# A change to a kernel

A Trainium2 kernel in raw Bass. Each change is traced through the code before it is run; then its result is given, and at the end why.

## The inputs

From the reference program:

~~~python
kernel_name = 'mk_flamingo_gated_d1_seqx_r4_4e4fe0'
~~~

The reference program's inputs, by name, type and shape:

~~~text
x: float32 [2, 1024, 256]
ctx_768: float32 [2, 64, 192]
g_xattn: float32 [1]
g_ffn: float32 [1]
L0_xattn_g_x: float32 [256]
L0_xattn_b_x: float32 [256]
L0_xattn_g_c: float32 [192]
L0_xattn_b_c: float32 [192]
L0_xattn_Wq: float32 [256, 1024]
L0_xattn_Wk: float32 [192, 1024]
L0_xattn_Wv: float32 [192, 1024]
L0_xattn_Wo: float32 [1024, 256]
L0_ffn_router_w: float32 [256, 8]
L0_ffn_router_b: float32 [8]
L0_ffn_w1: float32 [8, 256, 512]
L0_ffn_b1: float32 [8, 512]
L0_ffn_w2: float32 [8, 512, 256]
L0_ffn_b2: float32 [8, 256]
L0_ffn_sw1: float32 [2, 256, 512]
L0_ffn_sb1: float32 [2, 512]
L0_ffn_sw2: float32 [2, 512, 256]
L0_ffn_sb2: float32 [2, 256]
~~~

## The kernel

This version passes the check below. Parts that the changes do not touch are left out, as marked.

~~~python
import numpy as np
import concourse.bass as bass
from concourse import mybir
from contextlib import ExitStack
F32 = mybir.dt.float32
F32R = mybir.dt.float32r
I32 = mybir.dt.int32
U32 = mybir.dt.uint32
ALU = mybir.AluOpType
ACT = mybir.ActivationFunctionType
AX = mybir.AxisListType
P = 128
BATCH, SEQ, D = 2, 1024, 256
TOK = BATCH * SEQ
NT = TOK // P
TPB = SEQ // P
KD = D // P
H, DH, CTX, CDIM = 16, 64, 64, 192
NPAIR = H // 2
HJ = H * CTX
KC, CK = 2, CDIM // 2
E, S, HID = 8, 2, 512
HC = HID // P
SHC = S * HC
TOPK = 2
# ... lines 26 to 31 left out
SUB = 256
TPS = SUB // P
NSUB = TOK // SUB
EARLY = 6
PAIRS = SHC // 2
BANK = 512
INNER = H * DH
EPS = 1e-5
SCALE = 1.0 / np.sqrt(DH)
BIAS_ROWS = E + S
GROUPS = ((0, 4), (4, 8), (8, NT))
RANK_TILES = NT // 2
RANKED = (slice(0, RANK_TILES), slice(RANK_TILES, NT))
LEAD = 4
GROUP_OUT = 4
NAME_TILES = (E - 1) * NT + SLOT_TILES
NAME = 3
IN_FLIGHT = 4
# ... lines 50 to 55 stand in the diff
    st = ExitStack()
    with st:
        def sb(name, shape, dt=F32):
            return st.enter_context(nc.sbuf_tensor(name, shape, dt))
        def sem(name):
            return st.enter_context(nc.semaphore(name))
        psum = st.enter_context(nc.psum_tensor("psum", [P, 8 * BANK], F32))
        bank = [psum[:, i * BANK:(i + 1) * BANK] for i in range(8)]
# ... lines 64 to 67 left out
        HT_WORDS, W_WORDS, SW_WORDS = SHC * SUB, E * HC * D, S * KD * HID
        AT_X = 0
        AT_COLS = AT_X + NT * D
        AT_Y = AT_COLS + 2 * KD * SUB
        AT_YT = AT_Y + 2 * KC * INNER
        AT_W = AT_YT + KD * TOK
        AT_SW = AT_W + 2 * W_WORDS
        AT_STEP = AT_SW + 4 * SW_WORDS
# ... lines 76 to 82 left out
        def at_words(name, shape, word, dt=F32):
            return nc.alloc_sbuf_tensor_at(name, shape, dt, offset=origin + 4 * word)
# ... lines 85 to 90 left out
        A_WORDS = BATCH * KD * HJ
        A = split("A", [P, BATCH, KD, HJ], AT_W, AT_W + A_WORDS)
        VW = split("VW", [P, BATCH, NPAIR, D], AT_W + 2 * A_WORDS, AT_W + 3 * A_WORDS)
# ... lines 94 to 102 left out
        wk_sb = at_words("wk_sb", [P, KC, INNER], AT_Y)
        wv_sb = at_words("wv_sb", [P, KC, INNER], AT_Y + KC * INNER)
# ... lines 105 to 110 stand in the diff
                got.append(at_words(name, shape, word, dt))
                word += int(np.prod(shape[1:]))
                word = -(-word // 8) * 8
            return got, word
        (ctx_sb, cn, cnT, kbd, wqT), end = row_of(AT_W + 2 * A_WORDS, [
# ... lines 116 to 126 stand in the diff
        (vec_rows, cvec_rows, b2_rows, st1, ones, before, iota_e_i, iota_tile_i, iota_slot_i,
         iota_e, iota_tile, iota_slot, oh, chosen, run_a0, run_a1, run_b0, run_b1, run_e0, run_e1, full_tile, tiles_e,  tot, place, picked, pos_f, passed,
         emap_f, first_row, unused, two_u, ends_s, moved, moved_f, val, idx, prob, dif, ex, den, mv1, ve1, ra, rq, rb, r1, mx, sm, rinv, lg, v8, i8), end = row_of(scratch, [
# ... lines 130 to 140 left out
             ("tot", [P, NT, E], F32), ("place", [P, NT, E], F32), ("picked", [P, TOPK, NT, E], F32),
             ("pos_f", [P, TOPK, NT], F32), ("passed", [P, SLOT_TILES, E - 1], F32), ("emap_f", [P, SLOT_TILES], F32), ("first_row", [P, E], F32), ("unused", [P, 2, E], F32), ("two_u", [P, E], F32), ("ends_s", [P, E], F32),
             ("moved", [P, SLOT_TILES, E - 1], F32), ("moved_f", [P, SLOT_TILES], F32),
             ("val", [P, NT, TOPK], F32), ("idx", [P, NT, TOPK], F32), ("prob", [P, TOPK, NT], F32),
# ... lines 145 to 151 stand in the diff
        def shared_buffers(name, cols_at, stage_at):
            return (split(name + "_cols", [P, TPS, KD, P], cols_at, cols_at + KD * SUB),
                    at_words(name + "_stage", [P, 2, 2, SUB], stage_at),
                    split(name + "_hT", [P, SHC, SUB], stage_at + 4 * SUB, stage_at + 4 * SUB + HT_WORDS))
        early = shared_buffers("early", AT_COLS, AT_STEP)
        SUB_WORDS = 2 * KD * SUB + 4 * SUB + 2 * HT_WORDS
        late = shared_buffers("late", AT_W + W_WORDS, AT_W + W_WORDS + 2 * KD * SUB)
# ... lines 159 to 178 left out
        ident = sb("ident", [P, P])
        vec_col, cvec_col = sb("vec_col", [P, NVEC]), sb("cvec_col", [CK, NCVEC])
        sb1_col = vec_col[:, 0:SHC]
        gx_col, bx_col = (vec_col[:, SHC + i * KD:SHC + (i + 1) * KD] for i in range(2))
# ... lines 183 to 189 stand in the diff
        tg = sb("tg", [P, 2])
        half_tg = sb("half_tg", [P, 1])
        minus_half = sb("minus_half", [P, NT])
        eps_col, warm = sb("eps_col", [P, 1]), sb("warm", [P, 1])
# ... lines 194 to 205 left out
        ld_ctx, ld_cvec, ld_v, ld_o, ld_small, ld_gate, ld_b2, rows_moved = (
            sem(n) for n in ("ld_ctx", "ld_cvec", "ld_v", "ld_o", "ld_small", "ld_gate", "ld_b2", "rows_moved"))
        NK = 2
        ld_k = [sem(f"ld_k{i}") for i in range(NK)]
        NX, NQ = 4, 2
        ld_q = [sem(f"ld_q{i}") for i in range(NQ)]
        ld_x = [sem(f"ld_x{i}") for i in range(NX)]
        ld_sw, ld_w1, ld_w2 = (sem(n) for n in ("ld_sw", "ld_w1", "ld_w2"))
        consts, consts_a, counters, zeros_ready, names_filled, rows_zeroed, b2_hi, b2_ready = (
            sem(n) for n in ("consts", "consts_a", "counters", "zeros_ready", "names_filled", "rows_zeroed", "b2_hi",
                             "b2_ready"))
        cmv_ready, cve_ready, crc_ready, cn_ready, cnt_psum, cnt_ready = (
            sem(n) for n in ("cmv_ready", "cve_ready", "crc_ready", "cn_ready", "cnt_psum", "cnt_ready"))
        kv_zeroed, cvec_psum, cvec_ready, vec_psum, vec_ready, kv_psum, kv_ready, wqt_psum, wqt_ready = (
            sem(n) for n in ("kv_zeroed", "cvec_psum", "cvec_ready", "vec_psum", "vec_ready", "kv_psum", "kv_ready",
                             "wqt_psum", "wqt_ready"))
        wqt_act = sem("wqt_act")
        fold_psum, fold_hi, fold_lo, vw_psum, vw_hi, vw_lo = (
            sem(n) for n in ("fold_psum", "fold_hi", "fold_lo", "vw_psum", "vw_hi", "vw_lo"))
        st1_ready, mv1_ready, r1_step, r1_ready, tg_ready, htg_ready = (
            sem(n) for n in ("st1_ready", "mv1_ready", "r1_step", "r1_ready", "tg_ready", "htg_ready"))
        z_ready, zt_psum, xn_raw_ready, xn_hi_ready, xn_ready, s_psum, max_ready, sub_ready, exp_ready = (
            sem(n) for n in ("z_ready", "zt_psum", "xn_raw_ready", "xn_hi_ready", "xn_ready", "s_psum", "max_ready",
                             "sub_ready", "exp_ready"))
        half_ready, sum_ready, rcp_ready, p_ready, pt_psum, pt_hi_ready, pt_lo_ready, o_psum = (
            sem(n) for n in ("half_ready", "sum_ready", "rcp_ready", "p_ready", "pt_psum", "pt_hi_ready", "pt_lo_ready",
                             "o_psum"))
# ... lines 233 to 240 stand in the diff
        route, chosen_ready, count_psum, dif_ready, ex_ready, pos_ready, routed_all = (
            sem(n) for n in ("route", "chosen_ready", "count_psum", "dif_ready", "ex_ready", "pos_ready", "routed_all"))
        first_pair_used = sem("first_pair_used")
        cols_hi, cols_ready, comb_step, cur_ready, sh_psum, sh_raw, sh_hi, sh_lo, acc_psum, acc_free = (
            sem(n) for n in ("cols_hi", "cols_ready", "comb_step", "cur_ready", "sh_psum", "sh_raw",
                             "sh_hi", "sh_lo", "acc_psum", "acc_free"))
        names_ready, weights_kept, scattered = sem("names_ready"), sem("weights_kept"), sem("scattered")
        pair_summed, summed = sem("pair_summed"), sem("summed")
        table_loaded = [sem(f"table_loaded{i}") for i in range(IN_FLIGHT)]
        got = [sem(f"got{i}") for i in range(NT // GROUP_OUT)]
        xsl_loaded = [sem(f"xsl_loaded{i}") for i in range(2)]
        xsl2_loaded = [sem(f"xsl2_loaded{i}") for i in range(2)]
        half_used, sw_moved = (sem(n) for n in ("half_used", "sw_moved"))
        w1_moved = sem("w1_moved")
        xt_psum, xt_hi, xt_lo, b1_ready, h_psum, h_ready, ht_psum, ht_raw, ht_hi, ht_lo, ye_psum, ye_ready = (
            sem(n) for n in ("xt_psum", "xt_hi", "xt_lo", "b1_ready", "h_psum", "h_ready", "ht_psum", "ht_raw", "ht_hi",
                             "ht_lo", "ye_psum", "ye_ready"))
        y_stored = [sem(f"y_stored{i}") for i in range(2)]
        bias_psum = sem("bias_psum")
        out_ready, out_stored = sem("out_ready"), sem("out_stored")
# ... lines 261 to 266 left out
        def at(t):
            return bass.ds(t, 1)
        def peeled(t):
            return isinstance(t, int)
        STEPS = range(-LEAD, NT + 3)
        LOOP0, LOOP1 = LEAD, NT - LEAD
        ROWS_FIRST = (NT - 2, NT - 1, NT)
        TOGETHER = 4
        WQ_BANK, K_BANKS, VEC_BANK = 1, (5, 6), 7
# ... lines 276 to 284 left out
        def attention(eng, step, before={}):
            for i in range(STEPS.start, LOOP0):
                if i in before:
                    before[i]()
# ... lines 289 to 299 stand in the diff
        W1_HI = {1: (0, 1, 2), 2: (3, 4, 5), 3: (6, 7)}
        W2_HI = {3: (1,), 4: (2, 3, 4, 5), 5: (6, 7)}
# ... lines 302 to 324 left out
        def routed(eng, step, double, before={}):
# ... lines 326 to 339 left out
        ACC, LAST_ACC = 6, 2
# ... lines 341 to 347 left out
        def _(sp):
            sp.dma_start(ctx_sb[:, :], ctx.rearrange("b j c -> (b j) c")).then_inc(ld_ctx, 16)
            sp.dma_start(cvec_rows[KC:2 * KC, :], b_c.rearrange("(k p) -> k p", p=CK)).then_inc(ld_cvec, 16)
# ... lines 351 to 363 left out
                         sw1.rearrange("s (k p) n -> p s k n", p=P)).then_inc(ld_sw, 16)
            sp.dma_start(sw_raw[:, SW_WORDS:].rearrange("p (m n) -> p m n", m=SHC),
# ... lines 366 to 374 stand in the diff
            sp.wait_ge(zeros_ready, 3)
            sp.dma_start(names.rearrange("(p j) c -> p j c", p=P), no_names[:, :, :]).then_inc(names_filled, 16)
            def move_rows():
                sp.wait_ge(b2_ready, 1)
                sp.wait_ge(counters, 6)
                for b in range(BLOCKS):
                    for n in range(COPIES):
                        first = b * GAP + n * BIAS_ROWS
                        sp.dma_start(bias_rows[first:first + BIAS_ROWS, :].bitcast(F32),
                                     b2_split[n * GAP:n * GAP + BIAS_ROWS, :].bitcast(F32)).then_inc(rows_moved, 16)
            def keep_y(t):
                sp.wait_ge(y_ready, t + 1)
                sp.dma_start(y_row_tiles[t], ybuf[:, t % 2, :]).then_inc(y_kept[t % 2], 16)
# ... lines 388 to 398 left out
            sp.wait_ge(pos_ready, TOPK * len(RANKED))
            sp.wait_ge(names_filled, 16)
            sp.dma_start(w2_raw[:, :, :, :], w2.rearrange("e (m p) n -> p e m n", p=P)).then_inc(ld_w2, 16)
            sp.wait_ge(scattered, 16 * TOPK * NT)
# ... lines 403 to 438 left out
        def _(pool):
# ... lines 440 to 467 left out
            def twice_first(n_group):
                first, end = GROUPS[n_group]
                g, n = slice(first, end), n_group * 6
                pool.wait_ge(mv1_ready, end)
                nc.gpsimd.tensor_scalar(ve1[:, g], mv1[:, g, 1], EPS, None, ALU.add).then_inc(r1_step, 1)
# ... lines 473 to 476 left out
            def twice_last(n_group):
                first, end = GROUPS[n_group]
# ... lines 479 to 482 left out
                nc.gpsimd.tensor_scalar(rq[:, g], rq[:, g], EPS, None, ALU.add).then_inc(r1_step, 1)
# ... lines 484 to 490 left out
            def beside_last():
# ... lines 492 to 498 stand in the diff
                        pool.wait_ge(mv2_ready, i)
                        nc.gpsimd.tensor_tensor(ve2[:, q:q + 1], mv2[:, q, 1:2], eps_col[:, :], ALU.add).then_inc(ve2_ready, 1)
# ... lines 501 to 564 left out
            def gather(s):
# ... lines 566 to 578 left out
                into, loaded = (xsl3, xsl2_loaded) if d == 0 else (xsl2, xsl2_loaded) if wide(d) else (xsl, xsl_loaded)
# ... lines 580 to 623 left out
        def _(act):
# ... lines 625 to 638 left out
            def blocks(dst, n, src, scale):
                act.wait_ge(kv_psum, n + 1)
                g = n % 2
                src = src[:, :].rearrange("p (c b j) -> p c b j", c=NPAIR // 2, b=BATCH)
                for a in range(2):
                    rows = slice(a * DH, (a + 1) * DH)
                    nc.scalar.activation(dst[rows, g * 4:(g + 1) * 4, :, a * CTX:(a + 1) * CTX], src[rows],
                                         ACT.Copy, scale=float(scale)).then_inc(kv_ready, 1)
# ... lines 647 to 655 left out
            nc.scalar.activation(vec_col[:, :], bank[VEC_BANK][:, 0:NVEC], ACT.Copy).then_inc(vec_ready, 1)
# ... lines 657 to 668 left out
            def values_out(pieces):
                for n in pieces:
                    b, c = VW_ORDER[n]
                    act.wait_ge(vw_psum, n + 1)
                    nc.scalar.activation(VW[0][:, b, c:c + 2, :],
                                         bank[VW_BANKS[n]].rearrange("p (c n) -> p c n", c=2),
                                         ACT.Copy).then_inc(vw_hi, 1)
# ... lines 676 to 682 stand in the diff
                        act.wait_ge(sub_ready, i + 2)
                        nc.scalar.activation(Eb[q][:, :, :], Eb[q][:, :, :], ACT.Exp).then_inc(exp_ready, 1)
# ... lines 685 to 701 left out
                if has(i + 3):
# ... lines 703 to 705 left out
                    for k in range(KD):
                        last = nc.scalar.activation(xn_raw[:, q, k, :], bank[0][:, k * P:(k + 1) * P], ACT.Identity,
                                                    bias=bx_col[:, k:k + 1], scale=gx_col[:, k:k + 1])
# ... lines 709 to 728 stand in the diff
                    act.wait_ge(ld_sw, 32)
                    piece = bass.ds((i - LOOP0) * SW_PIECE, SW_PIECE)
                    nc.scalar.activation(sw_s[0][:, piece], sw_raw[:, piece], ACT.Copy).then_inc(sw_hi_ready, 1)
# ... lines 732 to 734 left out
            def w1_copy(e):
                if e == 0:
                    act.wait_ge(ld_w1, 16)
                nc.scalar.activation(w1_s[0][:, e, :, :], w1_raw[:, e, :, :], ACT.Copy).then_inc(w1_hi_ready, 1)
            W2_FREE = {1: 0, 2: 0, 3: 0, 4: 0, 5: 2, 6: 4, 7: 6, 0: 6}
            def w2_copy(e):
# ... lines 741 to 744 left out
                nc.scalar.activation(w2_s[0][:, e, :, :], w2_raw[:, e, :, :], ACT.Copy).then_inc(w2_hi_ready, 1)
            def activations(j, buffers):
                _, stage, _ = buffers
# ... lines 748 to 751 left out
            def activations_kept(c, j, buffers):
                _, stage, (hT_h, _) = buffers
                act.wait_ge(sh_raw, c * PAIRS + (j + 1))
                nc.scalar.activation(hT_h[:, 2 * j:2 * j + 2, :], stage[:, j % 2, :, :], ACT.Copy).then_inc(sh_hi, 1)
            def shared(c, buffers, pairs=range(PAIRS), copies=(), ahead=None):
                for j in pairs:
                    act.wait_ge(sh_psum, c * PAIRS + (j + 1))
                    if j == PAIRS - 1 and ahead and c > 1:
                        ahead()
                    if not (peeled(c) and (c in (0, LAST) and j < 2)):
                        act.wait_ge(sh_lo, c * PAIRS + (j - 1))
                    activations(j, buffers)
                    activations_kept(c, j, buffers)
                    if j == PAIRS - 1 and ahead and c == 1:
                        ahead()
                    if c == 1:
                        due = copies if j == PAIRS - 1 else ()
                    else:
                        due = copies[2:] if j == PAIRS - 1 else copies[j:j + 1] if j < 2 else ()
                    for copy in due:
                        copy()
# ... lines 773 to 787 left out
            def first_columns():
                act.wait_ge(yt_ready, TPS)
                act.wait_ge(names_filled, 16)
                columns(0, early)
# ... lines 792 to 798 stand in the diff
            warm_gelu()
            def copies(c):
                return ([lambda e=e: w1_copy(e) for e in W1_HI.get(c, ())]
                        + [lambda e=e: w2_copy(e) for e in W2_HI.get(c, ())])
# ... lines 803 to 809 left out
            def output(s, par):
                act.wait_ge(ye_psum, s + 1)
                if not peeled(s) or s >= 2:
                    act.wait_ge(y_stored[par], tiles_before(s, par))
                nc.scalar.activation(ysl[:, par, :], bank[6 + par][:, 0:D], ACT.Identity,
                                     scale=table[:, at(s), 2:3].rearrange("p a c -> p (a c)")).then_inc(ye_ready, 1)
# ... lines 816 to 819 left out
            def step(s, par):
                if s + 1 == DOUBLE0:
                    turned_wide(s + 1, 0)
                elif s + 1 < SLOT_TILES:
                    if s != SINGLE1:
                        turned(s + 1, 1 - par)
                else:
                    act.wait_ge(h_psum, SLOT_TILES)
                    columns(EARLY, late)
                if s == SINGLE1 + 1:
                    output(s - 3, 0)
                    output(s - 2, 1)
                elif s >= 2 and s != SINGLE1:
                    output(s - 2, par)
                act.wait_ge(ht_psum, s + 1 if s < DOUBLE0 else s + 1 - 2 * DOUBLES)
                act.wait_ge(b1_ready, s + 1)
                if s >= 1:
                    act.wait_ge(ht_lo, s)
                for m in range(HC):
                    last = nc.scalar.activation(hr[:, m, :], bank[4 + par][:, m * P:(m + 1) * P], ACT.Gelu,
                                                bias=b1_cur[:, par, m:m + 1])
                last.then_inc(ht_raw, 1)
                act.wait_ge(ht_raw, s + 1)
                if s == SINGLE1:
                    act.wait_ge(half_used, 2 * DOUBLES)
                nc.scalar.activation(hr_hi[:, par, :, :], hr[:, :, :], ACT.Copy).then_inc(ht_hi, 1)
            def double(d, par, s, j):
# ... lines 847 to 853 left out
                def kept(h):
# ... lines 855 to 885 left out
        def _(pe):
# ... lines 887 to 922 left out
            nc.tensor.transpose(bank[VEC_BANK][:, 0:NVEC], vec_rows[:, :], ident[0:NVEC, 0:NVEC]).then_inc(vec_psum, 1)
# ... lines 924 to 945 left out
            def values():
                pe.wait_ge(ld_o, 16)
                for n, (b, c0) in enumerate(VW_ORDER):
                    if n == 0:
                        pe.wait_ge(kv_ready, 6)
                    if VW_BANKS[n] == 0:
                        pe.wait_ge(xn_raw_ready, 2)
# ... lines 953 to 956 left out
                    for u in range(2):
                        last = nc.tensor.matmul(bank[VW_BANKS[n]][:, u * D:(u + 1) * D],
                                                vbd[:, c0 + u, b, :], wo_sb[:, c0 + u, :], start=True, stop=True)
# ... lines 960 to 966 stand in the diff
                        for c in range(NPAIR):
# ... lines 968 to 971 left out
                            if c == NPAIR // 2 and (fixed is None or i >= 2):
                                pe.wait_ge(yt_ready, i - 1)
                            last = nc.tensor.transpose(bank[6 + c // 4][:, (c % 4) * P:(c % 4 + 1) * P],
                                                       Eb[par][:, 2 * c:2 * c + 2, :].rearrange("p h j -> p (h j)"), ident[:, :])
                            if c % 4 == 3:
                                last.then_inc(pt_psum, 1)
# ... lines 978 to 985 stand in the diff
                            last = nc.tensor.transpose(bank[0][:, k * P:(k + 1) * P], zbuf[:, q, k * P:(k + 1) * P], ident[:, :])
                        last.then_inc(zt_psum, 1)
                def scores_ahead(halves=range(2)):
                    if has(i + 2):
# ... lines 990 to 1021 left out
                if fixed == NT - 2:
                    first_counts()
# ... lines 1024 to 1041 stand in the diff
                    for p_part, v_part in parts:
                        for c in range(NPAIR):
                            last = nc.tensor.matmul(bank[1][:, 0:D], p_part[:, c, :],
                                                    v_part[:, at(b), c, :].rearrange("p b n -> p (b n)"),
                                                    start=start and n == 0, stop=stop and n == NPAIR - 1)
                            n += 1
                    return last
                if has(i):
# ... lines 1050 to 1056 stand in the diff
                if fixed == NT:
                    hidden_first(4)
                    project_first(0, range(1))
                if has(i - 1):
                    pe.wait_ge(y_ready, i)
                    for k in range(KD):
                        last = nc.tensor.transpose(bank[7][:, k * P:(k + 1) * P], ybuf[:, q, k * P:(k + 1) * P], ident[:, :])
# ... lines 1064 to 1072 stand in the diff
                for j, us in parts or [(j, range(2)) for j in pairs]:
                    if (not peeled(c) or c >= 1) and 0 in us:
                        pe.wait_ge(sh_raw, (c - 1) * PAIRS + (j + 1))
# ... lines 1076 to 1092 left out
            def projection(buffers, acc):
# ... lines 1094 to 1105 left out
                def add_bias(turn, slot):
                    pe.wait_ge(cur_ready, turn_of(turn) + 1)
# ... lines 1108 to 1111 left out
            def project(c, buffers, with_bias=True, with_later=False, acc=ACC, bias=None, ahead=None):
                products, hT_h, hT_l, add_bias = projection(buffers, acc)
                turn, slot = bias or (c, 0)
                if acc == ACC:
                    pe.wait_ge(acc_free, c * TPS + TPS)
                for j in range(PAIRS):
                    if j == PAIRS - 1 and ahead:
                        ahead()
                    pe.wait_ge(sh_hi, c * PAIRS + (j + 1))
# ... lines 1121 to 1125 left out
                    if j >= 1:
                        pe.wait_ge(sh_lo, c * PAIRS + j)
                        products(j - 1, hT_l, sw2_s[0:1])
                pe.wait_ge(sh_lo, c * PAIRS + PAIRS)
# ... lines 1130 to 1151 left out
            def project_first_rest(j, tiles):
                pe.wait_ge(sh_lo, j + 1)
                products(j, hT_l, sw2_s[0:1], tiles=tiles)
            products, hT_h, hT_l, _ = projection(early, ACC)
# ... lines 1156 to 1161 stand in the diff
            for j in range(2, PAIRS):
                pe.wait_ge(sh_lo, j + 1)
                products(j, hT_l, sw2_s[0:1], stop=(j == PAIRS - 1))
# ... lines 1165 to 1175 left out
            def turn(s, par):
# ... lines 1177 to 1244 left out
            def step(s, par):
                pe.wait_ge(xt_lo, s + 1)
                if s < DOUBLE0:
                    if s >= 2:
                        pe.wait_ge(h_ready, s - 1)
                elif s < SINGLE1 + 2:
                    pe.wait_ge(ht_raw, s - 3)
                else:
                    pe.wait_ge(h_ready, s - 1 - 2 * DOUBLES)
                n, e = 0, expert(s)
                for x_part, w_part in ((xsT_hi, w1_s[0]), (xsT_hi, w1_s[1]), (xsT_lo, w1_s[0])):
                    for k in range(KD):
                        last = nc.tensor.matmul(bank[2 + par][:, :], x_part[:, k, :],
                                                w_part[:, at(e), k, :].rearrange("p e n -> p (e n)"),
                                                start=(n == 0), stop=(n == 3 * KD - 1))
                        n += 1
                last.then_inc(h_psum, 1)
                if s + 1 < SLOT_TILES:
                    fetch(s + 1, entry(s + 1))
                    if s + 1 == DOUBLE0:
                        turn_wide(xsl3, xsl2_loaded, 16, s + 1, 0)
                    else:
                        turn(s + 1, 1 - par)
                if s == SINGLE1 + 1:
                    give_wide(s - 3, 1)
                elif s >= 2 and s != SINGLE1:
                    if s == 2:
                        pe.wait_ge(w2_ready, E)
                        pe.wait_ge(acc_free, EARLY * TPS + 2)
                    give(s - 2, par, s - 2)
                if s < 2:
                    left_of_last_early(s)
                pe.wait_ge(h_ready, s + 1 if s < DOUBLE0 else s + 1 - 2 * DOUBLES)
                if s >= 2:
                    pe.wait_ge(ht_raw, s - 1)
                for m in range(HC):
                    last = nc.tensor.transpose(bank[4 + par][:, m * P:(m + 1) * P], hs[:, m * P:(m + 1) * P], ident[:, :])
                last.then_inc(ht_psum, 1)
# ... lines 1283 to 1320 left out
            pe.wait_ge(sh_raw, EARLY * PAIRS)
# ... lines 1322 to 1329 left out
            project(EARLY, late)
            pe.wait_ge(sh_raw, LAST * PAIRS + TPS)
            project(LAST, final, acc=LAST_ACC, bias=(EARLY, 1))
        @block.vector
# ... lines 1334 to 1339 stand in the diff
            nc.vector.bn_aggr(mvc[:, :], stc[:, :]).then_inc(cmv_ready, 1)
            dve.wait_ge(crc_ready, 1)
# ... lines 1342 to 1344 left out
            def rank_tables():
# ... lines 1346 to 1348 left out
                dve.wait_ge(cnt_psum, KC)
                nc.vector.tensor_scalar(cnT[0:CK, 1, :], bank[CN_BANKS[1]][0:CK, 0:P], gc_col[:, 1:2], bc_col[:, 1:2],
                                        ALU.mult, ALU.add).then_inc(cnt_ready, 1)
# ... lines 1352 to 1370 left out
            for n in WQ_DVE:
                dve.wait_ge(wqt_psum, n + 1)
                src = bank[WQ_BANK + n].rearrange("p (c k n) -> p c k n", c=2, k=KD)
                nc.vector.tensor_copy(wqT[:, n * 2:(n + 1) * 2, :, :], src).then_inc(wqt_ready, 1)
# ... lines 1375 to 1388 left out
            def values_rest(pieces):
                for n in pieces:
# ... lines 1391 to 1393 left out
                    nc.vector.tensor_tensor(VW[1][:, b, c:c + 2, :], bank[VW_BANKS[n]].rearrange("p (c n) -> p c n", c=2),
                                            VW[0][:, b, c:c + 2, :].bitcast(F32), ALU.subtract).then_inc(vw_lo, 1)
            def small_things():
                dve.wait_ge(ld_b2, (2 + 2 * COPIES) * 16)
                nc.vector.tensor_copy(b2_split[:, :], b2_rows[:, :]).then_inc(b2_hi, 1)
                dve.wait_ge(b2_hi, 1)
                r = slice(2 * GAP, 3 * GAP)
                nc.vector.tensor_tensor(b2_split[r, :], b2_rows[r, :], b2_split[r, :].bitcast(F32), ALU.subtract
                                        ).then_inc(b2_ready, 1)
# ... lines 1403 to 1409 stand in the diff
                    if has(i - 1):
                        dve.wait_ge(r2_ready, i)
                        if fixed is None or i >= 3:
                            dve.wait_ge(yt_psum, i - 2)
                            dve.wait_ge(y_kept[q], tiles_before(i - 1, q))
                        row = xs_all[:, at(i - 1), :].rearrange("p a d -> p (a d)")
                        nc.vector.tensor_scalar(ybuf[:, q, :], row, mv2[:, q, 0:1], r2[:, q:q + 1], ALU.subtract, ALU.mult
                                                ).then_inc(y_ready, 1)
                def maximum():
                    if has(i + 2):
# ... lines 1420 to 1433 stand in the diff
                    if fixed == LOOP0 - 1:
                        dve.wait_ge(r1_ready, len(GROUPS))
                    if fixed is None or i >= -2:
# ... lines 1437 to 1451 left out
                if has(i):
                    dve.wait_ge(pt_psum, i * 2 + 2)
                    dve.wait_ge(pt_hi_ready, i + 1)
                    nc.vector.tensor_tensor(pt_lo[:, :, :], psum[:, 6 * BANK:8 * BANK].rearrange("p (c n) -> p c n", c=NPAIR),
                                            pt_hi[:, :, :].bitcast(F32), ALU.subtract).then_inc(pt_lo_ready, 1)
# ... lines 1457 to 1464 left out
                if has(i + 1):
                    alone()
                    dve.wait_ge(half_ready, i + 2)
                    nc.vector.tensor_reduce(sm[:, q, :], half_sum[:, :, :], AX.X, ALU.add).then_inc(sum_ready, 1)
                    dve.wait_ge(sum_ready, i + 2)
                    nc.vector.reciprocal(rinv[:, q, :], sm[:, q, :]).then_inc(rcp_ready, 1)
# ... lines 1471 to 1473 left out
                if not turn and fixed not in ROWS_FIRST:
# ... lines 1475 to 1498 stand in the diff
            def link(ins):
# ... lines 1500 to 1507 left out
            def hidden_rest(c, j, buffers):
                _, stage, (hT_h, hT_l) = buffers
                dve.wait_ge(sh_hi, c * PAIRS + (j + 1))
# ... lines 1511 to 1513 left out
            def choose(n):
# ... lines 1515 to 1521 stand in the diff
                                                 idx[:, g, k].unsqueeze(2).broadcast_to([P, RANK_TILES, E]), ALU.is_equal))
                nc.vector.tensor_tensor(chosen[:, g, :], oh[:, 0, g, :], oh[:, 1, g, :], ALU.add).then_inc(chosen_ready, 1)
            def weigh(n):
# ... lines 1525 to 1529 left out
                if n == 0:
                    dve.wait_ge(names_ready, 2 * TOPK)
# ... lines 1532 to 1569 left out
            def bias_weights(c, *later):
                tiles = [comb[:, bass.ds(b * TPS, TPS), :] for b in (c, *later)]
# ... lines 1572 to 1596 left out
            def add_later(c):
                dve.wait_ge(bias_psum, c - DELAY + 1)
                for t in range(TPS):
                    row = xs_all[:, at((c - DELAY) * TPS + t), :].rearrange("p a d -> p (a d)")
                    nc.vector.scalar_tensor_tensor(row, bank[1][:, t * D:(t + 1) * D], half_tg[:, 0:1], row, ALU.mult,
# ... lines 1602 to 1607 stand in the diff
            dve.wait_ge(htg_ready, 1)
            for t in range(TPS):
# ... lines 1610 to 1717 left out
            def step(s, par):
                if s != SINGLE1:
                    bias_and_hidden(s, par)
                if s + 1 < SLOT_TILES:
                    fetch(s + 1, entry(s + 1))
                    if s + 1 == DOUBLE0:
                        turned_wide(s + 1, 0)
                    else:
                        turned(s + 1, 1 - par)
                if s >= 1 and s != SINGLE1:
                    hidden_left(s - 1, 1 - par)
                if s == DOUBLE0 - 3:
                    dve.wait_ge(sw_moved, 16)
                    dve.wait_ge(ht_psum, 1)
                    dve.wait_ge(w1_ready, E)
                    fetch(2, entry(tile_of(0)))
                    move_weights(0, 0)
                    move_weights(0, 1)
                if s == DOUBLE0 - 2:
                    fetch(3, entry(tile_of(1)))
                    move_weights(1, 0)
                if s == DOUBLE0 - 1:
                    move_weights(1, 1)
                if s + 1 == SLOT_TILES:
                    columns_rest(EARLY, late)
# ... lines 1743 to 1819 left out
~~~

## The check

Each version is built for the chip and then run in the instruction-level simulator with its race detector on. The run must end, and the outputs must be finite and agree with the reference within bounds. A version can fail by a data race, a semaphore race, a deadlock, NaN or inf, wrong values, a read of memory that it has not written, or a refusal by the build. The simulator fills memory that was never written with NaN and refuses most reads of bytes that still belong to an earlier tile. The race detector takes semaphore waits and drains, with what follows from them, as order. Queue order serves between TensorE's matmuls and transposes, except in the row-tile case below; on another engine it does not order a compute instruction's write after an earlier compute instruction's read, whatever the distance. It also counts as data races, when nothing orders them, two engines on one PSUM bank and 32-partition quadrant, reads included; two matmuls from different row tiles of one tiling mode into one bank and quadrant; and two Pool instructions in which different Q7 cores both read or both write the same 16 partitions, the cores being counted from each operand's start partition. A wait on an engine's compute instruction covers its earlier compute instructions. Most reads of SBUF or PSUM bytes last written under another tensor's name are refused, padding included.

## Change 1, to the kernel above

~~~diff
--- before.py
+++ after.py
@@ -50,6 +50,7 @@
 BACK = 4
 COPIES = 3
 GAP = 32
+GATED = P // GAP
 BLOCKS = P // GAP
 def build(nc, x, ctx, g_xattn, g_ffn, g_x, b_x, g_c, b_c, Wq, Wk, Wv, Wo,
           router_w, router_b, w1, b1, w2, b2, sw1, sb1, sw2, sb2, out):
@@ -105,6 +106,9 @@
         wq_sb = at_words("wq_sb", [P, KD, INNER], AT_YT)
         wo_sb = at_words("wo_sb", [P, NPAIR, D], AT_YT + KD * INNER)
         b2_split = at_words("b2_split", [COPIES * GAP, D], AT_Y, F32R)
+        yTb = at_words("yTb", [P, GATED, KD, P], AT_Y + D)
+        gate_cols = at_words("gate_cols", [P, P], AT_Y + D + GATED * KD * P)
+        assert D + (GATED * KD + 1) * P <= KC * INNER
         def row_of(word, specs):
             got = []
             for name, shape, dt in specs:
@@ -116,11 +120,11 @@
             ("ctx_sb", [P, CDIM], F32), ("cn", [P, CDIM], F32), ("cnT", [P, KC, P], F32),
             ("kbd", [P, NPAIR, BATCH, P], F32), ("wqT", [P, NPAIR, KD, P], F32)])
         assert end <= AT_W + 4 * A_WORDS
-        (Eb0, Eb1, half_sum, zbuf, xn_raw, xn_hi, xn_lo, pt_hi, pt_lo, ybuf, yTb, vbd), scratch = row_of(AT_STEP, [
+        (Eb0, Eb1, half_sum, zbuf, xn_raw, xn_hi, xn_lo, pt_hi, pt_lo, ybuf, vbd), scratch = row_of(AT_STEP, [
             ("Eb0", [P, H, CTX], F32), ("Eb1", [P, H, CTX], F32), ("half_sum", [P, H, CTX // 2], F32),
             ("zbuf", [P, 2, D], F32), ("xn_raw", [P, 2, KD, P], F32), ("xn_hi", [P, 2, KD, P], F32R),
             ("xn_lo", [P, 2, KD, P], F32R), ("pt_hi", [P, NPAIR, P], F32R), ("pt_lo", [P, NPAIR, P], F32R),
-            ("ybuf", [P, 2, D], F32), ("yTb", [P, 2, KD, P], F32), ("vbd", [P, NPAIR, BATCH, P], F32)])
+            ("ybuf", [P, 2, D], F32), ("vbd", [P, NPAIR, BATCH, P], F32)])
         Eb = (Eb0, Eb1)
         NVEC, NCVEC = SHC + 2 * KD + E * HC, 2 * KC
         PADT, PADE = RANK_TILES // 2, E // 2
@@ -145,7 +149,7 @@
              ("dif", [P, NT], F32), ("ex", [P, NT], F32), ("den", [P, NT], F32),
              ("mv1", [P, NT, 2], F32), ("ve1", [P, NT], F32), ("ra", [P, NT], F32), ("rq", [P, NT], F32),
              ("rb", [P, NT], F32), ("r1", [P, NT], F32), ("mx", [P, 2, H], F32), ("sm", [P, 2, H], F32),
-             ("rinv", [P, 2, H], F32), ("lg", [P, 2, E], F32), ("v8", [P, 2, 8], F32), ("i8", [P, 2, 8], U32)])
+             ("rinv", [P, 2, H], F32), ("lg", [P, GATED, E], F32), ("v8", [P, GATED, 8], F32), ("i8", [P, GATED, 8], U32)])
         assert AT_W2 <= scratch and end <= END, (scratch, end, END)
         run_t, run_e = ((run_a0, run_a1), (run_b0, run_b1)), (run_e0, run_e1)
         ohp = picked
@@ -183,7 +187,7 @@
         gc_col, bc_col = (cvec_col[:, i * KC:(i + 1) * KC] for i in range(2))
         b1_col = vec_col[:, NVEC - E * HC:]
         b1_cur = sb("b1_cur", [P, 2, HC])
-        rw_sb = sb("rw_sb", [P, KD, E])
+        rw_sb = sb("rw_sb", [P, KD, GAP])
         rb_bc = sb("rb_bc", [P, E])
         bias_rows = sb("bias_rows", [P, D], F32R)
         gate = sb("gate", [P, 2])
@@ -233,8 +237,9 @@
         x1_ready, st2_ready, mv2_ready, ve2_ready, r2_ready, y_ready = (
             sem(n) for n in ("x1_ready", "st2_ready", "mv2_ready", "ve2_ready", "r2_ready", "y_ready"))
         y_kept = [sem(f"y_kept{i}") for i in range(2)]
-        yt_psum, yt_ready, l_psum, l_ready, val_ready, idx_ready, top_kept = (
-            sem(n) for n in ("yt_psum", "yt_ready", "l_psum", "l_ready", "val_ready", "idx_ready", "top_kept"))
+        yt_psum, yt_ready, gates_psum, gates_kept, l_psum, l_ready, val_ready, idx_ready, top_kept = (
+            sem(n) for n in ("yt_psum", "yt_ready", "gates_psum", "gates_kept", "l_psum", "l_ready", "val_ready",
+                             "idx_ready", "top_kept"))
         sw_hi_ready, sw_ready, w1_hi_ready, w1_ready, w2_hi_ready, w2_ready = (
             sem(n) for n in ("sw_hi_ready", "sw_ready", "w1_hi_ready", "w1_ready", "w2_hi_ready", "w2_ready"))
         tables_ready, rank_read, runs_ready = sem("tables_ready"), sem("rank_read"), sem("runs_ready")
@@ -289,11 +294,30 @@
                 step(i, i % 2, lambda t: 0 <= t < NT, i)
             with eng.Fori(0, (LOOP1 - LOOP0) // TOGETHER) as j:
                 for u in range(TOGETHER):
-                    step(LOOP0 + u + j * TOGETHER, u % 2, lambda t: True, None, u == 0)
+                    step(LOOP0 + u + j * TOGETHER, u % 2, lambda t: True, None, u == 0, u, j)
             for i in range(LOOP1, STEPS.stop):
                 if i in before:
                     before[i]()
                 step(i, i % 2, lambda t: 0 <= t < NT, i)
+        LATE_GATES = {LOOP1 + 1: (2, LOOP1 - 4, GATED), LOOP1 + 3: (3, LOOP1, 2), LOOP1 + 5: (4, LOOP1 + 2, 2)}
+        LAST_GATES = len(LATE_GATES) + 1
+        assert LOOP0 == TOGETHER == GATED and LOOP1 == LOOP0 + 2 * TOGETHER and NT == LOOP1 + 4
+        def gated(i, fixed, u, j):
+            return (j, i - 5, GATED) if u == 1 else LATE_GATES.get(fixed)
+        def slot(t, u):
+            return t % GATED if peeled(t) else (u - 1) % GATED
+        def lower(n):
+            return 0 if peeled(n) and n == LAST_GATES else 6
+        def turned_to(n):
+            return (0, P) if peeled(n) and n > 2 else (1, D)
+        def topped(i, fixed, u, j):
+            if fixed is None:
+                return (j, i - u - LOOP0 + 2 * (u - 2), 2 * (u - 2), u == 3) if u >= 2 else None
+            for step_of, (n, first, tiles) in LATE_GATES.items():
+                if n < LAST_GATES and 1 <= fixed - step_of <= tiles // 2:
+                    m = 2 * (fixed - step_of - 1)
+                    return n, first + m, m, m + 2 == tiles
+            return None
         SW_PIECES = LOOP1 - LOOP0
         SW_PIECE = 2 * SW_WORDS // SW_PIECES
         SPLIT = 2
@@ -366,9 +390,9 @@
                          sw2.rearrange("s (m p) n -> p (s m) n", p=P)).then_inc(ld_sw, 16)
             sp.dma_start(gate[:, 0:1], g_xattn.partition_broadcast(P)).then_inc(ld_gate, 16)
             sp.dma_start(gate[:, 1:2], g_ffn.partition_broadcast(P)).then_inc(ld_gate, 16)
-            sp.dma_start(rw_sb[:, :, :], router_w.rearrange("(k p) e -> p k e", p=P)).then_inc(ld_b2, 16)
             sp.dma_start(rb_bc[:, :], router_b.partition_broadcast(P)).then_inc(ld_b2, 16)
-            sp.wait_ge(rows_zeroed, 1)
+            sp.wait_ge(rows_zeroed, 2)
+            sp.dma_start(rw_sb[:, :, 0:E], router_w.rearrange("(k p) e -> p k e", p=P)).then_inc(ld_b2, 16)
             for n in range(COPIES):
                 sp.dma_start(b2_rows[n * GAP:n * GAP + E, :], b2).then_inc(ld_b2, 16)
                 sp.dma_start(b2_rows[n * GAP + E:n * GAP + BIAS_ROWS, :], sb2).then_inc(ld_b2, 16)
@@ -492,7 +516,7 @@
                 columns_rest(0)
             nc.gpsimd.memset(vbd[:, :, :, :], 0.0).then_inc(kv_zeroed, 1)
             twice(0)
-            def step(i, par, has, fixed, turn=False):
+            def step(i, par, has, fixed, turn=False, u=None, j=None):
                 q = 1 - par
                 def scale_rows():
                     if has(i - 1):
@@ -676,7 +700,7 @@
             def gates():
                 act.wait_ge(ld_gate, 32)
                 nc.scalar.activation(tg[:, :], gate[:, :], ACT.Tanh).then_inc(tg_ready, 1)
-            def step(i, par, has, fixed, turn=False):
+            def step(i, par, has, fixed, turn=False, u=None, j=None):
                 q = 1 - par
                 def exponentials():
                     if has(i + 1):
@@ -709,20 +733,18 @@
                     last.then_inc(xn_raw_ready, 1)
                     act.wait_ge(xn_raw_ready, i + 4)
                     nc.scalar.activation(xn_hi[:, q, :, :], xn_raw[:, q, :, :], ACT.Copy).then_inc(xn_hi_ready, 1)
-                if has(i - 3):
-                    act.wait_ge(idx_ready, i - 2)
-                    nc.scalar.activation(val[:, at(i - 3), :].rearrange("p a k -> p (a k)"), v8[:, q, 0:TOPK], ACT.Copy
-                                         ).then_inc(top_kept, 1)
-                    nc.scalar.activation(idx[:, at(i - 3), :].rearrange("p a k -> p (a k)"), i8[:, q, 0:TOPK], ACT.Copy
-                                         ).then_inc(top_kept, 1)
                 if fixed == NT - 1:
                     activations_kept(0, 0, early)
+                due = gated(i, fixed, u, j)
+                if due:
+                    n, _, tiles = due
+                    act.wait_ge(gates_psum, n + 1)
+                    nc.scalar.activation(gate_cols[0:tiles * GAP, :], bank[lower(n)][0:tiles * GAP, 0:P], ACT.Copy
+                                         ).then_inc(gates_kept, 1)
                 if has(i - 1):
                     act.wait_ge(yt_psum, i)
-                    if fixed is None or i >= 3:
-                        act.wait_ge(l_psum, i - 2)
                     src = bank[7][:, 0:D].rearrange("p (k n) -> p k n", k=KD)
-                    nc.scalar.activation(yTb[:, q, :, :], src, ACT.Copy)
+                    nc.scalar.activation(yTb[:, slot(i - 1, u), :, :], src, ACT.Copy)
                     nc.scalar.activation(yT[:, at(i - 1), :, :].rearrange("p a k n -> p (a k) n"), src, ACT.Copy
                                          ).then_inc(yt_ready, 1)
                 if fixed is None:
@@ -792,7 +814,8 @@
             attention(act, step, {-3: fold_all_out, -2: values_blocks,
                                   NT - 3: exponent_and_columns, NT - 1: first_pair,
                                   NT: lambda: shared(0, early, range(1, 2)),
-                                  NT + 1: lambda: shared(0, early, range(2, PAIRS))})
+                                  NT + 1: lambda: shared(0, early, range(2, 3)),
+                                  NT + 2: lambda: shared(0, early, range(3, PAIRS))})
             act.wait_ge(yt_ready, NT)
             columns(1, early)
             exponent(1)
@@ -960,7 +983,7 @@
                     last.then_inc(vw_psum, 1)
                 pe.wait_ge(vw_lo, VW_BANKS.index(0) + 1)
                 pe.wait_ge(ld_b2, (2 + 2 * COPIES) * 16)
-            def step(i, par, has, fixed, turn=False):
+            def step(i, par, has, fixed, turn=False, u=None, j=None):
                 q = 1 - par
                 def weights():
                     if has(i):
@@ -978,8 +1001,6 @@
                 def columns_ahead():
                     if has(i + 3):
                         pe.wait_ge(z_ready, i + 4)
-                        if fixed is None or i >= 3:
-                            pe.wait_ge(l_ready, i - 2)
                         if fixed is None or i >= -2:
                             pe.wait_ge(xn_raw_ready, i + 3)
                         for k in range(KD):
@@ -1024,18 +1045,16 @@
                     hidden_first(0)
                 if fixed == NT:
                     hidden_first(3)
-                if has(i - 2):
-                    pe.wait_ge(yt_ready, i - 1)
-                    if has(i + 3):
-                        pe.wait_ge(xn_raw_ready, i + 4)
-                    if fixed is not None and i >= 3:
-                        pe.wait_ge(l_ready, i - 2)
-                    for k in range(KD):
-                        last = nc.tensor.matmul(bank[0][:, 0:E], yTb[:, par, k, :], rw_sb[:, k, :],
-                                                start=(k == 0), stop=(k == KD - 1))
-                    last.then_inc(l_psum, 1)
                 if fixed == NT - 1:
                     hidden_first(2)
+                def gates_of(n, first, tiles):
+                    for k in range(KD):
+                        for m in range(tiles):
+                            last = nc.tensor.matmul(bank[lower(n)][m * GAP:(m + 1) * GAP, 0:P], rw_sb[:, k, :],
+                                                    yTb[:, first % GATED + m if peeled(first) else m, k, :],
+                                                    start=(k == 0), stop=(k == KD - 1), tile_position=(0, m * GAP))
+                    last.then_inc(gates_psum, 1)
+                due = gated(i, fixed, u, j)
                 def output(parts, start, stop):
                     b = i // TPB
                     n = 0
@@ -1050,7 +1069,14 @@
                     pe.wait_ge(pt_hi_ready, i + 1)
                     if fixed is None or i >= 1:
                         pe.wait_ge(x1_ready, i)
-                    output(((pt_hi, VW[0]), (pt_hi, VW[1])), True, False)
+                    if u == 2 or fixed == LOOP1 + 2:
+                        pe.wait_ge(l_ready, 3 if j is None else j + 1)
+                    output(((pt_hi, VW[0]),), True, False)
+                    if due:
+                        pe.wait_ge(pt_lo_ready, i + 1)
+                    output(((pt_hi, VW[1]),), False, False)
+                    if due:
+                        gates_of(*due)
                     pe.wait_ge(pt_lo_ready, i + 1)
                     if fixed == 1 or not has(i + 2):
                         output(((pt_lo, VW[0]),), False, True).then_inc(o_psum, 1)
@@ -1064,9 +1090,20 @@
                     last.then_inc(yt_psum, 1)
                 if has(i) and has(i + 2) and fixed != 1:
                     output(((pt_lo, VW[0]),), False, True).then_inc(o_psum, 1)
+                if due and fixed != LOOP1 + 5:
+                    gates_back(due[0], due[2])
                 if fixed == NT:
                     project_first(1, range(1))
                     project_first_rest(0, range(1))
+                if fixed == LOOP1 + 5:
+                    pe.wait_ge(yt_ready, NT)
+                    pe.wait_ge(l_ready, LAST_GATES)
+                    gates_of(*due)
+            def gates_back(n, tiles):
+                into, at_col = turned_to(n)
+                pe.wait_ge(gates_kept, n + 1)
+                nc.tensor.transpose(bank[into][:, at_col:at_col + tiles * GAP], gate_cols[0:tiles * GAP, :],
+                                    ident[0:tiles * GAP, 0:tiles * GAP]).then_inc(l_psum, 1)
             def hidden(c, buffers, pairs=range(PAIRS), parts=None):
                 (cols_h, cols_l), _, _ = buffers
                 pe.wait_ge(cols_ready, c + 1)
@@ -1156,6 +1193,7 @@
             attention(pe, step, {-3: fold_all, -2: value_heads, -1: values})
             for j in range(2):
                 project_first(j, range(1, TPS))
+            gates_back(LAST_GATES, 2)
             for j in range(2, PAIRS):
                 project_first(j, range(TPS))
                 project_first_rest(j - 2, range(1, TPS) if j == 2 else range(TPS))
@@ -1334,6 +1372,7 @@
         def _(dve):
             dve.sem_inc(acc_free, 2)
             nc.vector.memset(b2_rows[:, :], 0.0).then_inc(rows_zeroed, 1)
+            nc.vector.memset(rw_sb[:, :, :], 0.0).then_inc(rows_zeroed, 1)
             dve.wait_ge(ld_ctx, 16)
             nc.vector.bn_stats(stc[:, :], ctx_sb[:, :]).then_inc(cmv_ready, 1)
             dve.wait_ge(cmv_ready, 1)
@@ -1403,7 +1442,7 @@
                 nc.vector.tensor_scalar(half_tg[:, :], tg[:, 1:2], 1.0 / S, None, ALU.mult).then_inc(htg_ready, 1)
             def alone():
                 dve.wait_ge(consts, 2)
-            def step(i, par, has, fixed, turn=False):
+            def step(i, par, has, fixed, turn=False, u=None, j=None):
                 q = 1 - par
                 scores = psum[:, (2 + 2 * par) * BANK:(4 + 2 * par) * BANK].rearrange("p (h j) -> p h j", h=H)
                 def rows():
@@ -1420,14 +1459,20 @@
                         alone()
                         dve.wait_ge(s_psum, i + 3)
                         nc.vector.tensor_reduce(mx[:, par, :], scores, AX.X, ALU.max).then_inc(max_ready, 1)
+                late = LATE_GATES.get(fixed - 1) if fixed is not None else None
+                chosen_from = j if u == 2 else late[0] if late and late[0] < LAST_GATES else None
                 if has(i - 1):
                     dve.wait_ge(o_psum, i)
+                    if u == 2 or fixed == LOOP1 + 2:
+                        dve.wait_ge(l_psum, chosen_from + 1)
                     row = xs_all[:, at(i - 1), :].rearrange("p a d -> p (a d)")
                     nc.vector.scalar_tensor_tensor(row, bank[1][:, 0:D], tg[:, 0:1], row, ALU.mult, ALU.add
                                                    ).then_inc(x1_ready, 1)
                     alone()
                     dve.wait_ge(x1_ready, i)
                     nc.vector.bn_stats(st2[:, q, :], row).then_inc(st2_ready, 1)
+                if chosen_from is not None:
+                    logits(chosen_from, late[2] if late else GATED)
                 if has(i + 4):
                     if fixed == 0:
                         dve.wait_ge(r1_ready, 2)
@@ -1475,24 +1520,36 @@
                     rows()
                 if fixed != 0:
                     maximum()
-                if has(i - 2):
-                    if fixed is None or i >= 4:
-                        dve.wait_ge(top_kept, 2 * i - 6)
-                    dve.wait_ge(l_psum, i - 1)
-                    nc.vector.tensor_tensor(lg[:, par, :], bank[0][:, 0:E], rb_bc[:, :], ALU.add).then_inc(l_ready, 1)
-                    alone()
-                    dve.wait_ge(l_ready, i - 1)
-                    nc.vector.max(v8[:, par, :], lg[:, par, :]).then_inc(val_ready, 1)
+                tops = topped(i, fixed, u, j)
+                if tops:
+                    largest(*tops[0:3])
                 if has(i + 2):
                     dve.wait_ge(max_ready, i + 3)
                     if fixed is None or i >= 0:
                         dve.wait_ge(pt_psum, i * 2 + 2)
                     nc.vector.tensor_tensor(Eb[par][:, :, :], scores, mx[:, par, :].unsqueeze(2).broadcast_to([P, H, CTX]),
                                             ALU.subtract).then_inc(sub_ready, 1)
-                if has(i - 2):
-                    alone()
-                    dve.wait_ge(val_ready, i - 1)
-                    nc.vector.max_index(i8[:, par, :], v8[:, par, :], lg[:, par, :]).then_inc(idx_ready, 1)
+                if tops:
+                    where_largest(*tops)
+            def logits(n, tiles):
+                from_bank, at_col = turned_to(n)
+                dve.wait_ge(l_psum, n + 1)
+                src = bank[from_bank][:, at_col:at_col + tiles * GAP].rearrange("p (m g) -> p m g", g=GAP)[:, :, 0:E]
+                nc.vector.tensor_tensor(lg[:, 0:tiles, :], src, rb_bc[:, :].unsqueeze(1).broadcast_to([P, tiles, E]), ALU.add
+                                        ).then_inc(l_ready, 1)
+            def largest(n, first, m):
+                dve.wait_ge(l_ready, n + 1)
+                for v in (m, m + 1):
+                    nc.vector.max(v8[:, v, :], lg[:, v, :]).then_inc(val_ready, 1)
+            def where_largest(n, first, m, kept):
+                dve.wait_ge(val_ready, first + 2)
+                for v in (m, m + 1):
+                    nc.vector.max_index(i8[:, v, :], v8[:, v, :], lg[:, v, :]).then_inc(idx_ready, 1)
+                if kept:
+                    tiles = bass.ds(first - m, m + 2)
+                    dve.wait_ge(idx_ready, first + 2)
+                    nc.vector.tensor_copy(val[:, tiles, :], v8[:, 0:m + 2, 0:TOPK]).then_inc(top_kept, 1)
+                    nc.vector.tensor_copy(idx[:, tiles, :], i8[:, 0:m + 2, 0:TOPK]).then_inc(top_kept, 1)
             fold_rest(0)
             dve.wait_ge(r1_ready, 1)
             count = [0]
@@ -1515,7 +1572,7 @@
                 g = RANKED[n]
                 if n == 0:
                     dve.wait_ge(tables_ready, TABLES)
-                dve.wait_ge(top_kept, 2 * (n + 1) * RANK_TILES)
+                dve.wait_ge(top_kept, 2 * (2 if n == 0 else LAST_GATES + 1))
                 nc.vector.tensor_tensor(dif[:, g], val[:, g, 1], val[:, g, 0], ALU.subtract).then_inc(dif_ready, 1)
                 for k in range(TOPK):
                     link(nc.vector.tensor_tensor(oh[:, k, g, :], iota_e[:, :].unsqueeze(1).broadcast_to([P, RANK_TILES, E]),
@@ -1602,6 +1659,9 @@
                                                    ALU.add)
             hidden_rest(0, 2, early)
             hidden_rest(0, 3, early)
+            logits(LAST_GATES, 2)
+            largest(LAST_GATES, NT - 2, 0)
+            where_largest(LAST_GATES, NT - 2, 0, True)
             columns_rest(1, early)
             choose(1)
             weigh(1)
~~~

### Trace

1. The diff, in order.
- `GATED = P // GAP` = 4.
- `yTb` becomes four slots and moves to `AT_Y + D`; `gate_cols` follows it. The old `yTb` leaves the `AT_STEP` row.
- `lg`, `v8`, `i8` get 4 slots; `rw_sb` becomes [P, KD, 32].
- Semaphores `gates_psum` and `gates_kept` are added.
- `attention` passes `u, j`; the schedule helpers are added.
- SP: `rw_sb` loads after `rows_zeroed` 2.
- ACT: the top-2 copies go, a bank copy to `gate_cols` comes, and pair 3 of `shared` moves to step 18.
- PE: per-tile logits become `gates_of` (bank 6, or 0 for the last) and `gates_back` (bank 1 or 0).
- DVE: a `rw_sb` memset, `logits`, `largest`, `where_largest`; `choose` counts anew.

2. Schedule. NT = 16, LOOP0 = 4, LOOP1 = 12. `gated` gives step 5 (n=0, tiles 0-3), step 9 (n=1, 4-7), step 13 (n=2, 8-11), step 15 (n=3, 12-13), step 17 (n=4, 14-15). Every tile is named once. `slot` gives tile 3 at step 4 the value (0-1)%4 = 3, and tile 4 at step 5 the value 0. Peeled tiles 14 and 15 go to 2 and 3, and `first % GATED + m` = 2, 3 agrees.

3. Does PE read `yTb` before it is written, now that `pe.wait_ge(yt_ready, i - 1)` is gone from the logits block? `weights` keeps `pe.wait_ge(yt_ready, i - 1)` at c == 4: value 4 at step 5, 12 at step 13, 14 at step 15. Those cover tiles 3, 11, 13. Step 17 has its own `pe.wait_ge(yt_ready, NT)`. The increment sits on the `yT` copy, after the `yTb` copy on the same engine. Ordered.

4. Can ACT overwrite a slot still being read? At step 5 ACT waits `gates_psum` 1 before it writes slot 0 for tile 4; at 9 it waits 2, at 13 it waits 3. Slots 2 and 3 for tiles 14 and 15 follow `gates_psum` 3 and 4. Closed. `gate_cols` is rewritten at step 9 after `gates_psum` 2, a PE instruction later than transpose n=0, and that covers the transpose.

5. Memory. `wk_sb` holds 2048 words from AT_Y. `yTb` takes words 256 to 1280 and `gate_cols` 1280 to 1408. `b2_split` ends at 256, so they are disjoint. `wk_sb` is consumed before the kv blocks that ACT waits for with `kv_psum`, before step 1. Other tenants of AT_Y are in left-out lines. The scratch start falls by 512 words and its content grows by 48, so `end <= END` is easier. `AT_W2 <= scratch` depends on a left-out value; the new start is AT_STEP + 9216 words. The early buffers end at AT_STEP + 5120, below it.

6. Bank 6. `gates_of` follows `pt_hi_ready` i+1 and `pt_lo_ready` i+1, so both readers of banks 6 and 7 are done. The next PE write to bank 6 is in the following step, after `gates_back` has waited `gates_kept`. The yT transposes go to bank 7 while ACT reads bank 6. No shared bank.

7. Is the tiled accumulation sound? k runs outside m, and each m has its own 32-partition quadrant. The Trainium skill's PSUM page puts the zero region at bank × quadrants written, so one m's start leaves the others' bits. The row tile is the full 128 for all, and the column tile equals the output's start partition. `rw_sb` columns 8 to 31 come from the memset, and the DMA waits `rows_zeroed` 2, so the padding is finite. PE's `ld_b2` wait is 8 × 16 = 128: one for rb, one for rw, six for the copies. It matches.

8. Bank 1. At step 5 the output group ends with stop, then `gates_back` writes columns 256 to 383. Can DVE be reading bank 1 then? DVE's read for tile 4 is covered by `x1_ready` 5. Its read for tile 5 in step 6 waits `l_psum` j+1. PE's step 6 output waits `l_ready` j+1, so the logits read is finished. Step 14 repeats this with 3 and 3. The start of the transpose clears bits only after the group closed.

9. Bank 0. The removed `l_ready` wait in `columns_ahead` guarded logits there; loop gates no longer use it, and z transposes stop at step 12. n=3 is turned into columns 128 to 191 at step 15 and read by DVE at 16. n=4 waits `l_ready` 4, writes columns 0 to 127, and ACT reads them. `gates_back(4)` waits `gates_kept` 5. DVE reads after `l_psum` 5, ahead of `columns_rest(1, early)`, which gates later hidden work through `cols_ready`.

10. Deadlock? PE step 5: ACT's gate copy sits after its z copy. The old PE code waited `xn_raw_ready` i+4 at the logits, so the z transposes precede this point. The gate copy precedes ACT's `yt_psum` wait, as `gates_of` precedes the yT transposes. DVE's step 6 wait on `l_psum` needs only PE step 5 and ACT step 5. Tail: PE 17 needs ACT 16 and DVE 16; ACT 17 first runs pair 2, which needs `sh_psum` 3 and `sh_lo` 1; it then meets `gates_psum` 5. Pair 3 at step 18 no longer stands before the gate copy. PE's next two project calls use pairs 0 and 1. No cycle among the printed lines.

11. DVE hazards. `topped` gives steps 6 and 7 first = 0 and 2; 10 and 11: 4 and 6; 14 and 15: 8 and 10; 16: 12; the tail: 14. `val_ready` and `idx_ready` rise by two each time, reaching first + 2 exactly. `lg` rewritten at step 10: all index reads were waited by `idx_ready` 4. `v8` rewritten at step 10 after the copies of step 7: DVE's own `x1_ready` waits in between cover them. Step 15 to 16: `x1_ready` 16 stands between. Step 16 to tail: `l_ready` 5 stands between. The kept ranges are ds(0,4), ds(4,4), ds(8,4), ds(12,2), ds(14,2).

12. `top_kept` reaches 4 after n=1 and 10 after n=4; `choose` waits 4 and 10. Tiles 0-7 are copied by step 11, before the peeled end. The U32 to F32 copy is SBUF to SBUF with conversion. The transposes take 128 or 64 rows with a matching identity.

13. Weighing. No printed line fails. The remaining risk is in left-out lines: `AT_W2`, other tenants of AT_Y, and users of bank 0 near step 17. The riskiest new access is the transpose into bank 1 beside DVE's reads, closed by `dve.wait_ge(l_psum, chosen_from + 1)` and PE's `l_ready` wait. The forecast is that the version passes.

Verdict before the run: it passes the check (chance of passing: 82 in 100).

### Result

The version failed with a data race.

~~~text
PsumBankConflict: PSUM bank conflict (core 0): PE WRITE(psum) and the earlier Activation READ(psum) both use PSUM bank 7, partitions 0-31, and nothing orders them: the earlier instruction is Activation instruction #180 and engine PE is only synchronized with Activation instructions through #178.
Prior Instruction I-1853 : ACT Activation out=[dt.float32@yT_51_set+3584:[[4096, 128], [1, 256]]] in=[dt.float32@psum_set+3584:[[4096, 128], [1, 256]], 0, 1, 0] func=ActivationFunctionType.Copy  update:S[yt_ready]++1
Current Instruction I-3767 :  PE Matmult wait:S[y_ready]>=16 out=[dt.float32@psum_set+3584:[[4096, 128], [1, 128]]] in=[dt.float32@ident_set:[[128, 128], [1, 128]], dt.float32@ybuf_87_set+256:[[512, 128], [1, 128]]] start_tensor_calc=True stop_tensor_calc=True is_transpose=True tile_size=(128, 128) tile_position=(0, 0) 
~~~

## Trying a fix

The message sets a PE transpose into bank 7 behind `y_ready` 16, so step 16 (`fixed == NT`, tile 15), against Activation #180, the `yT` copy that reads bank 7 and increments `yt_ready`. The latest such copy before it is tile 14's, made in step 15, which brings `yt_ready` to 15. PE is ordered only through Activation #178. Up to step 15 `weights` waits for `yt_ready` i - 1, but it runs under `has(i)`, false at 16. The change removed the logits block, whose `pe.wait_ge(yt_ready, i - 1)` also ran at 16. Trace step 3 checked that removal for reads of `yTb`, not for the overwrite of bank 7. A repair can make PE wait for `yt_ready` 15 before the step 16 transposes; directly before them is the narrowest place. Step 17 has no such transposes and waits for `NT` itself.

~~~diff
--- before.py
+++ after.py
@@ -1086,4 +1086,6 @@
                 if has(i - 1):
                     pe.wait_ge(y_ready, i)
+                    if fixed == NT:
+                        pe.wait_ge(yt_ready, i - 1)
                     for k in range(KD):
                         last = nc.tensor.transpose(bank[7][:, k * P:(k + 1) * P], ybuf[:, q, k * P:(k + 1) * P], ident[:, :])
~~~

At step 16 the wait asks for `yt_ready` 15, whose increment sits on tile 14's `yT` copy, so that read ends before bank 7 is written. ACT makes the copy in its step 15 and needs nothing from PE step 16 for it, as the old code's earlier wait for the same count shows; no deadlock should follow. The remaining risk is a fault hidden later, likely among bank 0 users around step 17 and the tail, partly in left-out lines. Chance of passing: 83 in 100.

The patched version passed the check.

The run confirms that waiting for `yt_ready` 15 at step 16 orders the bank 7 access and ends in time; the patched version was not run on a chip. This cures the fault: the transposes now start only after the copy's read. The change stays whole, and only the overlap of that read and write, which the rule forbids, is given up. The wait could also stand before `hidden_first(4)`, but would then hold that work too.

## Why change 1 failed

The deciding rule is in the check and the Trainium skill's PSUM page: two engines on one bank and quadrant need an order, and `y_ready`, which DVE raises, implies none after ACT's read. Before the change, the wait at the head of the logits block supplied it. That page makes the overlap a `PSUM_COLLISION` on trn2, with wrong reads, and nothing prevents the overlap (not run on a chip).

The trace in hindsight. Step 3 treated the removed `pe.wait_ge(yt_ready, i - 1)` as protection for `yTb` alone. It checked steps 5, 13, 15 and 17, where logits are now made, and never step 16. Its counts are right for `yTb`, but the same wait also released bank 7.

Step 6 set the yT transposes into bank 7 only against the gate copy: "The yT transposes go to bank 7 while ACT reads bank 6. No shared bank." ACT's own bank 7 read from the previous step was not tested.

The guards show the gap: `weights` starts with `if has(i):`, while the transposes run under `if has(i - 1):`, and with NT = 16 the two part at i = 16. Step 13's "No printed line fails" is therefore false, and it placed the remaining risk in left-out lines although the fault is in printed ones. The counts in steps 2, 7, 11 and 12 agree with the printed code.

To carry over. When a block with a semaphore wait is removed from a pipelined step, list every buffer and PSUM bank that the wait released, and find its replacement at each peeled step, above all where the surviving wait's guard (`has(i)`) and the write's guard (`has(i - 1)`) differ.
